# A change to a kernel

A Trainium2 kernel in raw Bass for eight cores. Each change is traced through the code before it is run; then its result is given, and at the end why.

## The inputs

From the reference program:

~~~python
kernel_name = 'mk_seq_preln_d1_jaxref_1024_203db6'
def setup_inputs(seed: int = 0):
    np.random.seed(seed)
    _w = jnp.asarray
    def _L0_attn_setup():
        import jax, jax.numpy as jnp
        import numpy as np
        from math import sqrt
        DIM = 1024
        RANK = 64
        B, T = (4, 4096)
        def _xavier(key, shape):
            fan_in, fan_out = (shape[1], shape[0])
            limit = sqrt(6.0 / (fan_in + fan_out))
            return jax.random.uniform(key, shape, jnp.float32, -limit, limit)
        key = jax.random.key(seed)
        kx, kq, kk, kv = jax.random.split(key, 4)
        return {'x': jax.random.normal(kx, (B, T, DIM), jnp.float32), 'Q': _xavier(kq, (RANK, DIM)), 'K': _xavier(kk, (RANK, DIM)), 'VO': _xavier(kv, (DIM, DIM))}
    _L0_attn_in = _L0_attn_setup()
    def _L0_ffn_setup():
        import jax, jax.numpy as jnp
        import numpy as np
        EPS = 1e-08
        key = jax.random.key(seed)
        kx, kw = jax.random.split(key)
        x = jax.random.normal(kx, (8, 4096, 1024), dtype=jnp.float32)
        weight = jax.random.normal(kw, (1024, 1024), dtype=jnp.float32) * (1.0 / np.sqrt(1024))
        return {'x': x, 'weight': weight}
    _L0_ffn_in = _L0_ffn_setup()
    _d = {
        "L0_attn_x": _L0_attn_in["x"],
        "L0_attn_Q": _L0_attn_in["Q"],
        "L0_attn_K": _L0_attn_in["K"],
        "L0_attn_VO": _L0_attn_in["VO"],
        "L0_ffn_weight": _L0_ffn_in["weight"],
    }
    _x0 = _d["L0_attn_x"]
    _d["L0_attn_x"] = jax.random.normal(jax.random.fold_in(jax.random.key(seed), 1), (4, 4096, 1024), dtype=_x0.dtype)
    del _x0
    return _d
~~~

## The kernel

This version passes the check below.

~~~python
import numpy as np
import concourse.bass as bass
import concourse.mybir as mybir
from concourse.bass_utils import run_bass_kernel_spmd
from contextlib import ExitStack
F32 = mybir.dt.float32
BF16 = mybir.dt.bfloat16
AX = mybir.AxisListType.X
AF = mybir.ActivationFunctionType
OP = mybir.AluOpType
D = 1024
R = 64
DC = 8
NT = 32
NQ = 16
NG = 8
NB = 4
NX = 10
MAGIC = 12582912.0
S1_EARLY = [(t, j) for j in range(NG) for t in range(4)]
S1_LEAD = [(t, j) for t in range(4, 8) for j in range(NG)]
S1_LATE = [(t, j) for t in range(8, NQ) for j in range(NG)]
S1_ALL = S1_EARLY + S1_LEAD + S1_LATE
S1_BANK = [(2, 3, 6, 7)[s % 4] for s in range(len(S1_EARLY))]
S1_BANK += [4 + s % 4 for s in range(len(S1_LEAD))] + [5 + s % 3 for s in range(len(S1_LATE))]
S1_END = {}
for s, (t, j) in enumerate(S1_ALL):
    S1_END[t // 4] = s + 1
S1_LAG = 7
def s1_bank_free(s):
    return max([u + 1 for u in range(s) if S1_BANK[u] == S1_BANK[s]], default=0)
S1_STEPS = [[] for _ in range(NT + 1)]
for s, (t, j) in enumerate(S1_EARLY):
    S1_STEPS[min(4 * j + 7 + t, NT)].append(s)
def kq_evicted(g):
    return 0 if g < 0 else g + 1 + min(g + 1, NB)
def share(n_items, first, last, slot):
    if not first <= slot <= last:
        return range(0)
    k, n = slot - first, last - first + 1
    return range(n_items * k // n, n_items * (k + 1) // n)
def st_share(n, slot):
    return share(NT, 16, 31, slot) if n == 0 else share(NT, 2, 31, slot)
VO_SLOT = {(t // 4 + 1) * 32 + 8 * (t % 4) + 1: t for t in range(NQ - 4)}
RS_SLOT = {k + 3: t for k, t in VO_SLOT.items()}
AT_SLOT = {k + 7: t for k, t in VO_SLOT.items()}
FF_SLOT = {k + 11: t for k, t in VO_SLOT.items()}
LAST = 32 * NB
WABS_SLOT = {8 + j // 2: (j - 1, j) for j in range(1, DC, 2)}
WTOT_SLOT = 12
WQ_SLOT = {16 + 2 * j: j for j in range(DC)}
TAIL = [("T", 11), ("F", 11), ("V", 12), ("V", 13), ("T", 12), ("V", 14), ("F", 12), ("T", 13), ("F", 13),
        ("V", 15), ("T", 14), ("F", 14), ("T", 15), ("F", 15)]
PAIRS = [(k, "V", t, 4) for k, t in VO_SLOT.items()] + [(k, "F", t, 4) for k, t in FF_SLOT.items() if k < LAST]
PAIRS = [x[1:] for x in sorted(PAIRS)]
PAIRS += [("F", 11, 4), ("V", 12, 2), ("V", 13, 0), ("V", 14, 4), ("F", 12, 2), ("F", 13, 0), ("V", 15, 2),
          ("F", 14, 4), ("F", 15, 0)]
PAIR_OF = {(kind, t): b for kind, t, b in PAIRS}
def pair_before(kind, t):
    at = [x[:2] for x in PAIRS].index((kind, t))
    same = [x[:2] for x in PAIRS[:at] if x[2] == PAIRS[at][2]]
    return same[-1] if same else None
def build_nc():
    nc = bass.Bass("TRN2", target_bir_lowering=False, dynamic_dma_scratch_size=4096)
    xb = nc.dram_tensor("xb", [128 * NT, D], F32, kind="ExternalInput").ap()
    kq = nc.dram_tensor("kq", [128, DC * 128], F32, kind="ExternalInput").ap()
    vo = nc.dram_tensor("vo", [D, D], F32, kind="ExternalInput").ap()
    wt = nc.dram_tensor("wt", [D, D], F32, kind="ExternalInput").ap()
    y = nc.dram_tensor("y", [128 * NQ, D], F32, kind="ExternalOutput").ap()
    es = ExitStack()
    with es:
        def sb(name, shape, dt=F32):
            return es.enter_context(nc.sbuf_tensor(name, shape, dt))
        def sem(name):
            return es.enter_context(nc.semaphore(name))
        xn = sb("xn", [128, NT * 1024], BF16)
        PT = [sb("PT0", [128, NT * 512], BF16), sb("PT1", [128, NT * 512], BF16)]
        VOc = sb("VOc", [128, DC * 1024], BF16)
        wq = sb("wq", [128, DC * 1024], BF16)
        xkT = sb("xkT", [66, NT * 128], BF16)
        xqT = sb("xqT", [66, NQ * 128], BF16)
        OT = [sb(f"OT{p}", [128, DC * 512], BF16) for p in range(2)]
        hx = [sb(f"hx{p}", [128, D]) for p in range(2)]
        hn = sb("hn", [128, D])
        aq = [sb(f"aq{p}", [128, D], BF16) for p in range(2)]
        aqT = sb("aqT", [128, D], BF16)
        KQT = sb("KQT", [128, DC * 128], BF16)
        ident = sb("ident", [128, 128], BF16)
        ones32 = sb("ones32", [128, 32], BF16)
        onesf = sb("onesf", [128, 128])
        sel = sb("sel", [128, 1])
        eps = sb("eps", [128, 1])
        mv = sb("mv", [128, 2 * NT])
        st6 = sb("st6", [128, 24])
        rstd = sb("rstd", [128, NT])
        lnv = sb("lnv", [128, NT])
        nmr = sb("nmr", [128, NT])
        pmax = sb("pmax", [128, NQ * NG])
        nm = sb("nm", [128, NQ])
        HL = sb("HL", [128, 2 * NQ], BF16)
        ssum = sb("ssum", [128, 512])
        rinv = sb("rinv", [128, NQ])
        asum8 = sb("asum8", [128, 8])
        wst = sb("wst", [128, 8])
        tst = sb("tst", [128, 8 * NQ])
        tst6 = sb("tst6", [128, 24])
        PT1f = PT[1][:].bitcast(F32)
        xs = [PT1f[:, 1024 * p:1024 * (p + 1)] for p in range(8)] + [hx[0][:], hx[1][:]]
        xnT = [PT[0][:, 8192 + 4096 * p:8192 + 4096 * (p + 1)] for p in range(2)]
        pb = [es.enter_context(nc.psum_tensor(f"pb{k}", [128, 512], F32)) for k in range(8)]
        pbh = [p[:].bitcast(BF16) for p in pb]
        d_kq, d_vo = sem("d_kq"), sem("d_vo")
        d_x = [sem(f"d_x{p}") for p in range(NX)]
        d_w = [sem(f"d_w{j}") for j in range(DC)]
        d_r = [sem(f"d_r{p}") for p in range(2)]
        d_o = [sem(f"d_o{p}") for p in range(2)]
        g_init, g_scaled, g_clip, g_xn = sem("g_init"), sem("g_scaled"), sem("g_clip"), sem("g_xn")
        v_seq = sem("v_seq")
        v_mv, v_nmr, v_s1 = sem("v_mv"), sem("v_nmr"), sem("v_s1")
        a_ln, a_rstd, a_xn, a_xT, a_kq = sem("a_ln"), sem("a_rstd"), sem("a_xn"), sem("a_xT"), sem("a_kq")
        t_xT, t_kq, t_s1 = sem("t_xT"), sem("t_kq"), sem("t_s1")
        v_HL, t_rows, v_rows = sem("v_HL"), sem("t_rows"), sem("v_rows")
        t_st, a_exp, t_pv, a_ot = sem("t_st"), sem("a_exp"), sem("t_pv"), sem("a_ot")
        t_sum, v_ss, t_sr, v_rinv = sem("t_sum"), sem("v_ss"), sem("t_sr"), sem("v_rinv")
        a_wabs, v_wsum, t_wtot, v_ws, a_wq = (sem("a_wabs"), sem("v_wsum"), sem("t_wtot"), sem("v_ws"),
                                              sem("a_wq"))
        t_vo, v_hop, v_mv2, a_ln2, a_rstd2 = sem("t_vo"), sem("v_hop"), sem("v_mv2"), sem("a_ln2"), sem("a_rstd2")
        v_aq, t_aT, a_aT, t_f, v_out = sem("v_aq"), sem("t_aT"), sem("a_aT"), sem("t_f"), sem("v_out")
        block = es.enter_context(nc.Block())
        @block.sync
        def _(e):
            for i in range(NT):
                if i >= NX:
                    e.wait_ge((a_xn, g_xn)[i % 2], (i - NX) // 2 + 1)
                e.dma_start(out=xs[i % NX], in_=xb[128 * i:128 * (i + 1), :]).then_inc(d_x[i % NX], 16)
            for j in (2, 3, 4, 5, 6, 7, 0, 1):
                e.wait_ge((a_xn, g_xn)[j % 2], ((NT - 1 - j) // NX * NX + j) // 2 + 1)
                e.dma_start(out=xs[j], in_=wt[128 * j:128 * (j + 1), :]).then_inc(d_w[j], 16)
            def load(t):
                if t >= 2:
                    e.wait_ge(d_o[t % 2], 16 * (t // 2))
                e.dma_start(out=hx[t % 2][:], in_=xb[128 * t:128 * (t + 1), :]).then_inc(d_r[t % 2], 16)
            load(0)
            load(1)
            for t in range(NQ):
                e.wait_ge(v_out, 2 * t + 2)
                e.dma_start(out=y[128 * t:128 * (t + 1), :], in_=hx[t % 2][:]).then_inc(d_o[t % 2], 16)
                if t + 2 < NQ:
                    load(t + 2)
            e.wait_ge(d_o[0], 16 * (NQ // 2))
            e.wait_ge(d_o[1], 16 * (NQ // 2))
        @block.gpsimd
        def _(e):
            e.dma_start(out=KQT[:], in_=kq[:]).then_inc(d_kq, 16)
            e.memset(ident[:], 0.0).then_inc(g_init, 1)
            e.wait_ge(g_init, 1)
            e.affine_select(out=ident[:], in_=ident[:], compare_op=OP.not_equal, fill=1.0,
                            base=0, pattern=[[-1, 128]], channel_multiplier=1).then_inc(g_init, 1)
            e.memset(ones32[:], 1.0).then_inc(g_init, 1)
            e.memset(onesf[:], 1.0).then_inc(g_init, 1)
            e.memset(sel[:], 1.0 / 32.0).then_inc(g_init, 1)
            e.memset(eps[:], 1e-5).then_inc(g_init, 1)
            e.wait_ge(g_init, 6)
            e.memset(xkT[64:66, :], 1.0).then_inc(g_init, 1)
            e.wait_ge(g_init, 7)
            e.memset(xqT[64:66, :], 0.0).then_inc(g_init, 1)
            for i in range(1, NT, 2):
                e.wait_ge(d_x[i % NX], 16 * (i // NX + 1))
                e.wait_ge(a_rstd, i // 2 + 1)
                e.tensor_scalar(out=xn[:, 1024 * i:1024 * (i + 1)], in0=xs[i % NX], scalar1=mv[:, 2 * i:2 * i + 1],
                                scalar2=rstd[:, i:i + 1], op0=OP.subtract, op1=OP.mult).then_inc(g_xn, 1)
            e.dma_start(out=VOc[:].rearrange("p (c f) -> p c f", f=1024),
                        in_=vo.rearrange("(c p) f -> p c f", p=128)).then_inc(d_vo, 16)
            e.wait_ge(v_ws, 1)
            for j in range(DC):
                e.tensor_scalar(out=xs[j], in0=xs[j], scalar1=wst[:, 2:3], scalar2=MAGIC,
                                op0=OP.mult, op1=OP.add).then_inc(g_scaled, 1)
                e.wait_ge(g_scaled, j + 1)
                e.tensor_scalar(out=xs[j], in0=xs[j], scalar1=MAGIC + 1.0, scalar2=MAGIC - 1.0,
                                op0=OP.min, op1=OP.max).then_inc(g_clip, 1)
        @block.vector
        def _(e):
            done = [0]
            def own(inst):
                done[0] += 1
                inst.then_inc(v_seq, 1)
            def settle():
                e.wait_ge(v_seq, done[0])
            def half_stats(i, eh):
                p = 12 * (i % 2) + 6 * eh
                own(e.bn_stats(out=st6[:, p:p + 6], in_=xs[i % NX][:, 512 * eh:512 * eh + 512]))
                return done[0]
            def aggregate(i, after):
                p = 12 * (i % 2)
                e.wait_ge(v_seq, after)
                e.bn_aggr(out=mv[:, 2 * i:2 * i + 2], in_=st6[:, p:p + 12]).then_inc(v_mv, 1)
            def shift(k):
                c = slice(2 * k, 2 * k + 2)
                e.wait_ge(a_rstd, k + 1)
                e.scalar_tensor_tensor(out=nmr[:, c], in0=mv[:, 4 * k:4 * k + 4].rearrange("p (t two) -> p t two", two=2)[:, :, 0],
                                       scalar=-1.0, in1=rstd[:, c], op0=OP.mult, op1=OP.mult).then_inc(v_nmr, 1)
            def s1_max(s):
                t, j = S1_ALL[s]
                e.wait_ge(t_s1, s + 1)
                e.reduce_max(out=pmax[:, NG * t + j:NG * t + j + 1], in_=pb[S1_BANK[s]][:], axis=AX).then_inc(v_s1, 1)
            def negmax(n):
                e.wait_ge(v_s1, S1_END[n])
                own(e.tensor_reduce(out=nm[:, 4 * n:4 * n + 4],
                                    in_=pmax[:, 4 * NG * n:4 * NG * (n + 1)].rearrange("p (t j) -> p t j", j=NG),
                                    axis=AX, op=OP.max, negate=True))
                hl = HL[:, 8 * n:8 * n + 8].rearrange("p (t two) -> p t two", two=2)
                settle()
                own(e.tensor_copy(out=hl[:, :, 0], in_=nm[:, 4 * n:4 * n + 4]))
                settle()
                e.tensor_tensor(out=hl[:, :, 1], in0=nm[:, 4 * n:4 * n + 4], in1=hl[:, :, 0],
                                op=OP.subtract).then_inc(v_HL, 1)
            def rows(n):
                e.wait_ge(t_rows, n + 1)
                e.tensor_copy(out=xqT[64:66, 512 * n:512 * n + 512], in_=pb[7][64:66, :]).then_inc(v_rows, 1)
            both = 0
            for i in range(NT):
                e.wait_ge(d_x[i % NX], 16 * (i // NX + 1))
                if i >= 2:
                    e.wait_ge(v_mv, i - 1)
                half_stats(i, 0)
                if i:
                    aggregate(i - 1, both)
                both = half_stats(i, 1)
                if i >= S1_LAG:
                    for s in S1_STEPS[i - S1_LAG]:
                        s1_max(s)
                if i >= 2 and i % 2 == 0:
                    shift((i - 2) // 2)
            aggregate(NT - 1, both)
            shift(NT // 2 - 1)
            for now in S1_STEPS[NT - S1_LAG:]:
                for s in now:
                    s1_max(s)
            negmax(0)
            rows(0)
            def weight_scale():
                e.wait_ge(a_wabs, DC)
                e.reduce_sum(out=wst[:, 0:1], in_=asum8[:], axis=AX).then_inc(v_wsum, 1)
                e.wait_ge(t_wtot, 1)
                own(e.tensor_scalar(out=wst[:, 1:2], in0=pb[4][:, 0:1], scalar1=1.0 / (D * D), scalar2=1e-8,
                                    op0=OP.mult, op1=OP.add))
                settle()
                own(e.reciprocal(out=wst[:, 2:3], in_=wst[:, 1:2]))
                e.tensor_scalar_mul(out=wst[:, 3:4], in0=wst[:, 1:2], scalar1=1.0 / 127.0).then_inc(v_ws, 1)
                settle()
            def row_sums(n):
                e.wait_ge(t_sum, n + 1)
                e.tensor_copy(out=ssum[:], in_=pb[7][:]).then_inc(v_ss, 1)
            def row_inv(n):
                e.wait_ge(t_sr, n + 1)
                e.reciprocal(out=rinv[:, 4 * n:4 * n + 4], in_=pb[7][:, 0:4]).then_inc(v_rinv, 1)
            def chain(t):
                p = t % 2
                s = tst[:, 8 * t:8 * t + 8]
                b = PAIR_OF["V", t]
                e.wait_ge(t_vo, t + 1)
                e.wait_ge(d_r[p], 16 * (t // 2 + 1))
                e.wait_ge(v_rinv, t // 4 + 1)
                for eh in range(2):
                    c = slice(512 * eh, 512 * eh + 512)
                    e.scalar_tensor_tensor(out=hx[p][:, c], in0=pb[b + eh][:], scalar=rinv[:, t:t + 1],
                                           in1=hx[p][:, c], op0=OP.mult, op1=OP.add).then_inc(v_hop, 1)
                for eh in range(2):
                    e.wait_ge(v_hop, 2 * t + eh + 1)
                    own(e.bn_stats(out=tst6[:, 12 * p + 6 * eh:12 * p + 6 * eh + 6],
                                   in_=hx[p][:, 512 * eh:512 * eh + 512]))
                settle()
                e.bn_aggr(out=s[:, 0:2], in_=tst6[:, 12 * p:12 * p + 12]).then_inc(v_mv2, 1)
                e.wait_ge(v_mv2, t + 1)
                own(e.tensor_scalar(out=hn[:], in0=hx[p][:], scalar1=s[:, 0:1], scalar2=None, op0=OP.subtract))
                settle()
                own(e.tensor_reduce(out=s[:, 2:3], in_=hn[:], axis=AX, op=OP.max, apply_absolute_value=True))
                settle()
                e.wait_ge(a_rstd2, t + 1)
                own(e.tensor_scalar(out=s[:, 4:5], in0=s[:, 2:3], scalar1=s[:, 3:4], scalar2=1e-8,
                                    op0=OP.mult, op1=OP.add))
                settle()
                own(e.reciprocal(out=s[:, 5:6], in_=s[:, 4:5]))
                settle()
                own(e.tensor_scalar(out=s[:, 6:7], in0=s[:, 5:6], scalar1=s[:, 3:4], scalar2=127.0,
                                    op0=OP.mult, op1=OP.mult))
                own(e.tensor_tensor(out=s[:, 7:8], in0=s[:, 4:5], in1=wst[:, 3:4], op=OP.mult))
                settle()
                own(e.tensor_scalar(out=hn[:], in0=hn[:], scalar1=s[:, 6:7], scalar2=MAGIC,
                                    op0=OP.mult, op1=OP.add))
                settle()
                if t >= 2:
                    e.wait_ge(t_aT, t - 1)
                e.tensor_scalar(out=aq[p][:], in0=hn[:], scalar1=MAGIC, scalar2=None,
                                op0=OP.subtract).then_inc(v_aq, 1)
            def out_rows(t):
                p = t % 2
                b = PAIR_OF["F", t]
                e.wait_ge(t_f, t + 1)
                for eh in range(2):
                    c = slice(512 * eh, 512 * eh + 512)
                    e.scalar_tensor_tensor(out=hx[p][:, c], in0=pb[b + eh][:], scalar=tst[:, 8 * t + 7:8 * t + 8],
                                           in1=hx[p][:, c], op0=OP.mult, op1=OP.add).then_inc(v_out, 1)
            for kb in range(NT):
                s1_max(S1_END[0] + kb)
            negmax(1)
            rows(1)
            for n in range(NB):
                for slot in range(8 if n == 0 else 0, 32):
                    k = 32 * n + slot
                    if n == 0:
                        for s in share(2 * NT, 10, 28, slot):
                            s1_max(S1_END[1] + s)
                        if slot == 29:
                            negmax(2)
                            negmax(3)
                        if slot == 31:
                            row_sums(0)
                    if k == WTOT_SLOT:
                        weight_scale()
                    if n >= 1 and slot == 0:
                        row_inv(n - 1)
                    if 1 <= n < 3 and slot == 1:
                        rows(n + 1)
                    if n >= 1 and slot == 4:
                        row_sums(n)
                    if k in VO_SLOT:
                        chain(VO_SLOT[k])
                    if k in FF_SLOT:
                        out_rows(FF_SLOT[k])
            row_inv(NB - 1)
            out_rows(11)
            chain(12)
            chain(13)
            out_rows(12)
            chain(14)
            out_rows(13)
            chain(15)
            out_rows(14)
            out_rows(15)
        @block.scalar
        def _(e):
            def rstd_of(k):
                c = slice(2 * k, 2 * k + 2)
                e.wait_ge(v_mv, 2 * k + 2)
                e.activation(out=lnv[:, c], in_=mv[:, 4 * k:4 * k + 4].rearrange("p (t two) -> p t two", two=2)[:, :, 1],
                             func=AF.Ln, bias=eps[:, 0:1]).then_inc(a_ln, 1)
                e.wait_ge(a_ln, k + 1)
                e.activation(out=rstd[:, c], in_=lnv[:, c], func=AF.Exp, scale=-0.5).then_inc(a_rstd, 1)
            def normalise(i):
                e.wait_ge(v_nmr, i // 2 + 1)
                e.activation(out=xn[:, 1024 * i:1024 * (i + 1)], in_=xs[i % NX], func=AF.Identity,
                             bias=nmr[:, i:i + 1], scale=rstd[:, i:i + 1]).then_inc(a_xn, 1)
            def evict_xT(i):
                g, r = divmod(i, 4)
                e.wait_ge(t_xT, i + 1)
                if g >= 2:
                    e.wait_ge(t_kq, g - 1)
                e.copy(out=xnT[g % 2].rearrange("p (c f) -> p c f", f=512)[:, :, 128 * r:128 * r + 128],
                       in_=pbh[4 + i % 2].rearrange("p (c f) -> p c f", f=128)).then_inc(a_xT, 1)
            def evict_kq(g):
                e.wait_ge(t_kq, g + 1)
                e.copy(out=xkT[0:64, 512 * g:512 * g + 512], in_=pb[g % 2][0:64, :]).then_inc(a_kq, 1)
                if g < NB:
                    e.mul(out=xqT[0:64, 512 * g:512 * g + 512], in_=pb[g % 2][64:128, :],
                          mul=1.0 / 32.0).then_inc(a_kq, 1)
            e.wait_ge(g_init, 8)
            rstd_of(0)
            for i in range(NT):
                if i % 2 == 0 and i + 2 < NT:
                    rstd_of(i // 2 + 1)
                if i % 2 == 0:
                    normalise(i)
                if i >= 2:
                    evict_xT(i - 2)
                if i >= 7 and i % 4 == 3:
                    evict_kq(i // 4 - 1)
            evict_xT(NT - 2)
            evict_xT(NT - 1)
            evict_kq(NG - 1)
            def exps(n, kb):
                e.wait_ge(t_st, NT * n + kb + 1)
                if n == 1 and kb % 4 == 0:
                    e.wait_ge(a_wq, kb // 4 + 1)
                if n >= 2 and kb == 0:
                    e.wait_ge(t_pv, DC * (n - 1))
                    e.wait_ge(t_sum, n - 1)
                e.activation(out=PT[n % 2][:, 512 * kb:512 * kb + 512], in_=pb[2 + kb % 2][:],
                             func=AF.Exp).then_inc(a_exp, 1)
            def evict_ot(n, c):
                e.wait_ge(t_pv, DC * n + c + 1)
                if n >= 2 and c == 0:
                    e.wait_ge(t_vo, 4 * (n - 1))
                e.copy(out=OT[n % 2][:, 512 * c:512 * c + 512], in_=pb[c % 2][:]).then_inc(a_ot, 1)
            def weight_abs(j):
                e.wait_ge(d_w[j], 16)
                if j:
                    e.wait_ge(a_wabs, j)
                e.activation(out=hn[:], in_=xs[j], func=AF.Abs, accum_out=asum8[:, j:j + 1]).then_inc(a_wabs, 1)
            def weight_quant(j):
                e.wait_ge(g_clip, j + 1)
                e.activation(out=wq[:, 1024 * j:1024 * (j + 1)], in_=xs[j], func=AF.Copy, bias=-MAGIC).then_inc(a_wq, 1)
            def rstd2(t):
                s = tst[:, 8 * t:8 * t + 8]
                e.wait_ge(v_mv2, t + 1)
                e.activation(out=s[:, 3:4], in_=s[:, 1:2], func=AF.Ln, bias=eps[:, 0:1]).then_inc(a_ln2, 1)
                e.wait_ge(a_ln2, t + 1)
                e.activation(out=s[:, 3:4], in_=s[:, 3:4], func=AF.Exp, scale=-0.5).then_inc(a_rstd2, 1)
            def evict_aT(t):
                e.wait_ge(t_aT, t + 1)
                if t:
                    e.wait_ge(t_f, t)
                e.copy(out=aqT[:], in_=pbh[6]).then_inc(a_aT, 1)
            for kb in range(NT):
                exps(0, kb)
            evict_ot(0, 0)
            evict_ot(0, 1)
            for n in range(NB):
                for slot in range(8 if n == 0 else 0, 32):
                    k = 32 * n + slot
                    if slot % 4 == 3:
                        evict_ot(n, slot // 4)
                    if k in WQ_SLOT:
                        weight_quant(WQ_SLOT[k])
                    if n + 1 < NB:
                        for kb in st_share(n, slot):
                            exps(n + 1, kb)
                    if k in WABS_SLOT:
                        for j in WABS_SLOT[k]:
                            weight_abs(j)
                    if k in RS_SLOT:
                        rstd2(RS_SLOT[k])
                    if k in AT_SLOT and k < LAST:
                        evict_aT(AT_SLOT[k])
            evict_aT(11)
            rstd2(12)
            rstd2(13)
            evict_aT(12)
            rstd2(14)
            evict_aT(13)
            rstd2(15)
            evict_aT(14)
            evict_aT(15)
        @block.tensor
        def _(e):
            def xpose(i):
                e.wait_ge((a_xn, g_xn)[i % 2], i // 2 + 1)
                if i >= 2:
                    e.wait_ge(a_xT, i - 1)
                for j in range(DC):
                    last = e.transpose(pbh[4 + i % 2][:, 128 * j:128 * j + 128],
                                       xn[:, 1024 * i + 128 * j:1024 * i + 128 * j + 128], ident[:])
                last.then_inc(t_xT, 1)
            def project(g):
                e.wait_ge(a_xT, 4 * g + 4)
                if g >= 2:
                    e.wait_ge(a_kq, kq_evicted(g - 2))
                for c in range(DC):
                    last = e.matmul(pb[g % 2][:], KQT[:, 128 * c:128 * c + 128], xnT[g % 2][:, 512 * c:512 * c + 512],
                                    start=(c == 0), stop=(c == DC - 1))
                last.then_inc(t_kq, 1)
            def s1(s):
                t, j = S1_ALL[s]
                e.wait_ge(a_kq, kq_evicted(max(t // 4, j)))
                if s1_bank_free(s):
                    e.wait_ge(v_s1, s1_bank_free(s))
                e.matmul(pb[S1_BANK[s]][:], xqT[0:66, 128 * t:128 * t + 128], xkT[0:66, 512 * j:512 * j + 512],
                         start=True, stop=True).then_inc(t_s1, 1)
            def rows(n):
                e.wait_ge(v_HL, n + 1)
                if n >= 2:
                    e.wait_ge(v_rinv, n - 1)
                for r in range(4):
                    t = 4 * n + r
                    last = e.matmul(pb[7][64:66, 128 * r:128 * r + 128], HL[:, 2 * t:2 * t + 2], ident[:],
                                    start=True, stop=True)
                last.then_inc(t_rows, 1)
            def st(n, kb):
                e.wait_ge(v_rows, n + 1)
                if NT * n + kb >= 2:
                    e.wait_ge(a_exp, NT * n + kb - 1)
                else:
                    e.wait_ge(v_s1, max(u + 1 for u in range(len(S1_EARLY)) if S1_BANK[u] == 2 + kb))
                e.matmul(pb[2 + kb % 2][:], xkT[0:66, 128 * kb:128 * kb + 128], xqT[0:66, 512 * n:512 * n + 512],
                         start=True, stop=True).then_inc(t_st, 1)
            def pv(n, c, kb):
                if kb == 0 and DC * n + c >= 2:
                    e.wait_ge(a_ot, DC * n + c - 1)
                if c < 1:
                    e.wait_ge(a_exp, NT * n + kb + 1)
                last = e.matmul(pb[c % 2][:], xn[:, 1024 * kb + 128 * c:1024 * kb + 128 * c + 128],
                                PT[n % 2][:, 512 * kb:512 * kb + 512], start=(kb == 0), stop=(kb == NT - 1))
                if kb == NT - 1:
                    last.then_inc(t_pv, 1)
            def sums(n):
                if n == 0:
                    e.wait_ge(v_s1, len(S1_ALL))
                elif n < 3:
                    e.wait_ge(v_rows, n + 2)
                else:
                    e.wait_ge(v_rinv, n)
                for r in range(8):
                    for q in range(4):
                        last = e.matmul(pb[7][32 * q:32 * q + 32, :], ones32[:],
                                        PT[n % 2][:, 512 * (4 * r + q):512 * (4 * r + q) + 512],
                                        start=(r == 0), stop=(r == 7))
                last.then_inc(t_sum, 1)
            def sum_rows(n):
                e.wait_ge(v_ss, n + 1)
                for r in range(4):
                    last = e.matmul(pb[7][:, r:r + 1], ssum[:, 128 * r:128 * r + 128], sel[:], start=True, stop=True)
                last.then_inc(t_sr, 1)
            def pair_free(kind, t):
                prev = pair_before(kind, t)
                if prev is None:
                    e.wait_ge(v_ws, 1)
                elif prev[0] == "V":
                    e.wait_ge(v_hop, 2 * prev[1] + 2)
                else:
                    e.wait_ge(v_out, 2 * prev[1] + 2)
            def proj_out(t):
                n, r = divmod(t, 4)
                b = PAIR_OF["V", t]
                pair_free("V", t)
                if t == 0:
                    e.wait_ge(d_vo, 16)
                for c in range(DC):
                    e.wait_ge(a_ot, DC * n + c + 1)
                    for eh in range(2):
                        last = e.matmul(pb[b + eh][:], OT[n % 2][:, 512 * c + 128 * r:512 * c + 128 * r + 128],
                                        VOc[:, 1024 * c + 512 * eh:1024 * c + 512 * eh + 512],
                                        start=(c == 0), stop=(c == DC - 1))
                last.then_inc(t_vo, 1)
            def apose(t):
                e.wait_ge(v_aq, t + 1)
                if t:
                    e.wait_ge(a_aT, t)
                for j in range(DC):
                    last = e.transpose(pbh[6][:, 128 * j:128 * j + 128], aq[t % 2][:, 128 * j:128 * j + 128], ident[:])
                last.then_inc(t_aT, 1)
            def ffn(t):
                b = PAIR_OF["F", t]
                e.wait_ge(a_aT, t + 1)
                if t == 0:
                    e.wait_ge(a_wq, DC)
                pair_free("F", t)
                for j in range(DC):
                    for oh in range(2):
                        last = e.matmul(pb[b + oh][:], aqT[:, 128 * j:128 * j + 128],
                                        wq[:, 1024 * j + 512 * oh:1024 * j + 512 * oh + 512],
                                        start=(j == 0), stop=(j == DC - 1))
                last.then_inc(t_f, 1)
            e.wait_ge(g_init, 8)
            e.wait_ge(d_kq, 16)
            for i in range(NT):
                xpose(i)
                if i >= 5 and i % 4 == 1:
                    project(i // 4 - 1)
                for s in S1_STEPS[i]:
                    s1(s)
            project(NG - 1)
            for s in S1_STEPS[NT]:
                s1(s)
            rows(0)
            st(0, 0)
            st(0, 1)
            for kb in range(NT):
                pv(0, 0, kb)
                pv(0, 1, kb)
                if kb + 2 < NT:
                    st(0, kb + 2)
                s1(S1_END[0] + kb)
            for n in range(NB):
                for slot in range(8 if n == 0 else 0, 32):
                    k = 32 * n + slot
                    now = share(2 * NT, 10, 28, slot) if n == 0 else range(0)
                    for kb in range(8):
                        pv(n, slot // 4, 8 * (slot % 4) + kb)
                        if kb % 2 == 1 and kb // 2 < len(now):
                            s1(S1_END[1] + now[kb // 2])
                    if n == 0:
                        if slot == 9:
                            rows(1)
                            e.wait_ge(v_rows, 2)
                        if slot == 31:
                            sums(0)
                    if k == WTOT_SLOT:
                        e.wait_ge(v_wsum, 1)
                        e.matmul(pb[4][:, 0:1], onesf[:], wst[:, 0:1], start=True, stop=True).then_inc(t_wtot, 1)
                    if n >= 1 and slot == 0:
                        sum_rows(n - 1)
                    if 1 <= n < 3 and slot == 1:
                        rows(n + 1)
                    if n >= 1 and slot == 4:
                        sums(n)
                    if n + 1 < NB:
                        for kb in st_share(n, slot):
                            st(n + 1, kb)
                    if k in VO_SLOT:
                        proj_out(VO_SLOT[k])
                    if k in AT_SLOT:
                        apose(AT_SLOT[k])
                    if k in FF_SLOT:
                        ffn(FF_SLOT[k])
            sum_rows(NB - 1)
            for kind, t in TAIL:
                if kind == "V":
                    proj_out(t)
                elif kind == "T":
                    apose(t)
                else:
                    ffn(t)
    return nc
_NC_CACHE = {}
def get_nc():
    if "nc" not in _NC_CACHE:
        _NC_CACHE["nc"] = build_nc()
    return _NC_CACHE["nc"]
def kernel(L0_attn_x, L0_attn_Q, L0_attn_K, L0_attn_VO, L0_ffn_weight):
    x = np.ascontiguousarray(np.asarray(L0_attn_x, dtype=np.float32))
    q = np.asarray(L0_attn_Q, dtype=np.float32)
    k = np.asarray(L0_attn_K, dtype=np.float32)
    vo = np.ascontiguousarray(np.asarray(L0_attn_VO, dtype=np.float32))
    wt = np.ascontiguousarray(np.asarray(L0_ffn_weight, dtype=np.float32).T)
    kq = np.concatenate([k, q], axis=0).T.reshape(DC, 128, 128)
    kq = np.ascontiguousarray(kq.transpose(1, 0, 2).reshape(128, DC * 128))
    nc = get_nc()
    in_maps = []
    for c in range(8):
        b, h = c // 2, c % 2
        xb = np.ascontiguousarray(
            np.concatenate([x[b, 2048 * h:2048 * (h + 1)],
                            x[b, 2048 * (1 - h):2048 * (2 - h)]], axis=0))
        in_maps.append({"xb": xb, "kq": kq, "vo": vo, "wt": wt})
    res = run_bass_kernel_spmd(nc, in_maps, core_ids=list(range(8)))
    out = np.empty((4, 4096, 1024), dtype=np.float32)
    for c in range(8):
        b, h = c // 2, c % 2
        out[b, 2048 * h:2048 * (h + 1)] = res.results[c]["y"]
    return out
~~~

## The check

Each version is built for the chip and then run in the instruction-level simulator with its race detector on. The run must end, and the outputs must be finite and agree with the reference within bounds. A version can fail by a data race, a semaphore race, a deadlock, NaN or inf, wrong values, a read of memory that it has not written, or a refusal by the build. The simulator fills memory that was never written with NaN and refuses most reads of bytes that still belong to an earlier tile. The race detector takes semaphore waits and drains, with what follows from them, as order. Queue order serves between TensorE's matmuls and transposes, except in the row-tile case below; on another engine it does not order a compute instruction's write after an earlier compute instruction's read, whatever the distance. It also counts as data races, when nothing orders them, two engines on one PSUM bank and 32-partition quadrant, reads included; two matmuls from different row tiles of one tiling mode into one bank and quadrant; and two Pool instructions in which different Q7 cores both read or both write the same 16 partitions, the cores being counted from each operand's start partition. A wait on an engine's compute instruction covers its earlier compute instructions. Most reads of SBUF or PSUM bytes last written under another tensor's name are refused, padding included.

## Change 1, to the kernel above

~~~diff
--- before.py
+++ after.py
@@ -90,6 +90,7 @@
         onesf = sb("onesf", [128, 128])
         sel = sb("sel", [128, 1])
         eps = sb("eps", [128, 1])
+        first = sb("first", [128, 1])
         mv = sb("mv", [128, 2 * NT])
         st6 = sb("st6", [128, 24])
         rstd = sb("rstd", [128, NT])
@@ -151,7 +152,6 @@
             e.wait_ge(d_o[1], 16 * (NQ // 2))
         @block.gpsimd
         def _(e):
-            e.dma_start(out=KQT[:], in_=kq[:]).then_inc(d_kq, 16)
             e.memset(ident[:], 0.0).then_inc(g_init, 1)
             e.wait_ge(g_init, 1)
             e.affine_select(out=ident[:], in_=ident[:], compare_op=OP.not_equal, fill=1.0,
@@ -164,6 +164,8 @@
             e.memset(xkT[64:66, :], 1.0).then_inc(g_init, 1)
             e.wait_ge(g_init, 7)
             e.memset(xqT[64:66, :], 0.0).then_inc(g_init, 1)
+            e.dma_start(out=KQT[:], in_=kq[:]).then_inc(d_kq, 16)
+            e.wait_ge(g_init, 8)
             for i in range(1, NT, 2):
                 e.wait_ge(d_x[i % NX], 16 * (i // NX + 1))
                 e.wait_ge(a_rstd, i // 2 + 1)
@@ -223,13 +225,17 @@
                 if i >= 2:
                     e.wait_ge(v_mv, i - 1)
                 half_stats(i, 0)
-                if i:
+                if i > 4:
                     aggregate(i - 1, both)
                 both = half_stats(i, 1)
+                if i < 4:
+                    aggregate(i, both)
+                if i == 1:
+                    shift(0)
                 if i >= S1_LAG:
                     for s in S1_STEPS[i - S1_LAG]:
                         s1_max(s)
-                if i >= 2 and i % 2 == 0:
+                if i >= 4 and i % 2 == 0:
                     shift((i - 2) // 2)
             aggregate(NT - 1, both)
             shift(NT // 2 - 1)
@@ -364,7 +370,8 @@
                 if g < NB:
                     e.mul(out=xqT[0:64, 512 * g:512 * g + 512], in_=pb[g % 2][64:128, :],
                           mul=1.0 / 32.0).then_inc(a_kq, 1)
-            e.wait_ge(g_init, 8)
+            e.wait_ge(g_init, 6)
+            e.activation(out=first[:], in_=eps[:], func=AF.Ln, bias=eps[:, 0:1])
             rstd_of(0)
             for i in range(NT):
                 if i % 2 == 0 and i + 2 < NT:
@@ -550,10 +557,12 @@
                                         wq[:, 1024 * j + 512 * oh:1024 * j + 512 * oh + 512],
                                         start=(j == 0), stop=(j == DC - 1))
                 last.then_inc(t_f, 1)
-            e.wait_ge(g_init, 8)
-            e.wait_ge(d_kq, 16)
+            e.wait_ge(g_init, 2)
             for i in range(NT):
                 xpose(i)
+                if i == 5:
+                    e.wait_ge(d_kq, 16)
+                    e.wait_ge(g_init, 8)
                 if i >= 5 and i % 4 == 1:
                     project(i // 4 - 1)
                 for s in S1_STEPS[i]:
~~~

### Trace

1. Hunks in order.
 - `first = sb("first", [128, 1])`: a new fp32 SBUF tensor, 4 bytes per partition.
 - Pool: the `KQT` load (`d_kq`) moves from the head to after the last init memset, and a new `e.wait_ge(g_init, 8)` precedes the `xn` loop.
 - Vector: `aggregate` and `shift` are re-timed for the first trips (`st6`, `mv`, `nmr`, `v_seq`, `v_mv`, `v_nmr`).
 - Scalar: the head wait drops from `g_init` 8 to 6, and a Ln activation from `eps` into `first` is added.
 - Tensor: the head waits become `g_init >= 2`. The `d_kq` and `g_init >= 8` waits move to trip 5, after `xpose(5)`.

2. Space. The large tensors in bytes per partition: `xn` 65536, `PT` 65536, `VOc`+`wq` 32768, `xkT`+`xqT` 12288, `OT` 16384, `hx` 8192, `hn` 4096, `aq` 4096, `aqT`+`KQT` 4096. These sum to 212992. The small ones add `ident` 256, `ones32` 64, `onesf` 512, `sel`/`eps` 8, `mv` 256, `st6` 96, three of 128, `pmax` 512, `nm`/`HL` 128, `ssum` 2048, `rinv` 64, and 672 for the last four, so 217992. The Trainium skill gives 224 KiB = 229376 active per partition; less the kernel's own 4096 of scratch that is 225280. About 7 KiB is spare, and 4 bytes (or a padded 32) fit. The later tensors keep 4-byte alignment.

3. Pool: is the moved load still legal and timely? `KQT` is read only by `project`, first at trip 5, and `e.wait_ge(d_kq, 16)` stands ahead of that call. `KQT` is not touched by any memset, and its DMA was not ordered against them before either, having no shared bytes.

4. Pool neighbours. `memset(xqT[64:66, :])` starts at partition 64, so its core numbering differs from that of the full-partition `tensor_scalar` into `xn`. Formerly `a_rstd` implied the scalar engine's wait on 8; that chain now gives only 6. Does anything still separate them? The added `e.wait_ge(g_init, 8)` on Pool does, directly. The earlier waits at 6 and 7 between the memsets remain. The wait is on Pool's own earlier increments, all already issued, so it cannot block.

5. Vector, first trips.
 - i=0: halves give `v_seq` 1 and 2; the `i > 4` test is false; `aggregate(0, 2)` gives `v_mv` 1.
 - i=1: halves give 3 and 4; `aggregate(1, 4)` gives `v_mv` 2; then `shift(0)` waits `a_rstd >= 1`.
 - i=2: needs `v_mv >= 1`, aggregates 2, giving 3. The old shift condition `i >= 2` is now `i >= 4`, so no second `shift(0)`.
 - i=3: needs 2, aggregates 3, giving 4.
 - i=4: needs 3, no aggregate on either test; `shift(1)`.
 - i=5: needs 4; after `half_stats(5, 0)` comes `aggregate(4, both)` with `both` = 10, the second half of tile 4; `v_mv` 5.
 - i=6: needs 5; `aggregate(5)`, `v_mv` 6; `shift(2)`.

6. Is tile 4 skipped or doubled? `i < 4` covers tiles 0 to 3 at once, `i > 4` covers 4 to 30 one trip late, and the tail does 31. That is 32 increments in tile order. The shifts are 0 at i=1, 1 to 14 at i=4, 6, ..., 30, and 15 at the end: sixteen, in order, so `v_nmr >= i // 2 + 1` keeps its meaning.

7. `st6` reuse. Trip i writes half i%2, last read by the aggregate of i-2, and `e.wait_ge(v_mv, i - 1)` demands exactly that aggregate. At i=5 it demands 4, which means tile 3 is aggregated. At i=6 it demands 5, which means tile 4 is, done in trip 5. Each aggregate waits for `v_seq` of the tile's second half, which also covers the first.

8. Could the blocking `shift(0)` form a cycle? It needs `a_rstd` 1. Scalar waits `g_init` 6, runs the new activation, then `rstd_of(0)` needs `v_mv` 2, issued just before the shift. No cycle. `shift(1)` at i=4 needs `a_rstd` 2, hence `v_mv` 4, reached at i=3; scalar issues `rstd_of(1)` before `normalise(0)`. `rstd_of(2)` needs `v_mv` 6, reached in trip 6 before `shift(2)`. In a middle trip, i=20, `aggregate(19)` gives 20 and `shift(9)` needs `a_rstd` 10, hence `v_mv` 20: satisfied, with the timing of the old code. The tail supplies 32 for `rstd_of(15)`. The ten initial `xs` loads need no release, so trips 0 to 9 have their data.

9. `shift` reads `mv` and `rstd`. `a_rstd >= k+1` follows from scalar having waited `v_mv >= 2k+2`, so the same-engine read of `mv` is ordered by semaphore, which matters because the Trainium skill warns that Vector's drain is no such fence.

10. Scalar at 6. `eps` is the sixth increment; Pool increments arrive in its instruction order and a wait covers earlier ones. The new activation reads `eps` as input and as a `[128,1]` bias: Ln(2e-5), finite. `first` is written once and read nowhere, so a missing increment leaves nothing unordered. Do scalar writes meet the memsets of increments 7 and 8? `evict_kq` writes partitions 0:64 of `xkT` and `xqT`; the memsets write 64:66. No bytes are shared.

11. Tensor at 2. `xpose(0)` to `xpose(5)` read `ident`, finished by the `affine_select` that is increment 2, and `xn`, covered by `a_xn` or `g_xn`. Banks 4 and 5 are fresh, and reuse waits `a_xT`. What used 8? `s1` reads rows 64:66, but its earliest step is `min(4*0+7+0, NT)` = 7, past trip 5. `ones32`, `onesf` and `sel` are read later still. Vector's `rows(n)` overwrites `xqT[64:66]` after `t_rows`, which follows the tensor engine's wait on 8 at trip 5, so its write-after-write against the memset stays ordered.

12. `xs` refills wait `a_xn` or `g_xn` of the tile ten back; those imply `v_nmr` or `a_rstd`, hence `v_mv` and both statistics reads of the tile. The retiming leaves this intact.

13. Weighing: no fault was found. The riskiest access is Pool's full-partition write of `xn` after the partition-64 memset, once the scalar wait fell to 6; Pool's new `e.wait_ge(g_init, 8)` closes it. Next is the split aggregation around tile 4, whose counts come out at 32 and 16. The forecast is a pass.

Verdict before the run: it passes the check (chance of passing: 93 in 100).

### Result

The version passed the check.

## Why change 1 passed

A near version failed with a data race:

~~~text
RaceCondition: Serialization hazard (Pool instruction with Q7 core 0 writing SBUF partitions 64-79 then Pool instruction with Q7 core 4 writing SBUF partitions 64-79): the earlier instruction is Pool instruction #12 and engine Pool is only synchronized with Pool instructions through #11 when the current instruction issues; two Q7 cores both reading, or both writing, the same 16 SBUF partitions at the same time can corrupt data and hang the Pool engine (seen on trn2 hardware). Make the Pool engine wait for the earlier instruction's completion before it issues the current one.
Earlier instruction:
[cut]
~~~

From that version to this one:

~~~diff
--- before.py
+++ after.py
@@ -166,4 +166,5 @@
             e.memset(xqT[64:66, :], 0.0).then_inc(g_init, 1)
             e.dma_start(out=KQT[:], in_=kq[:]).then_inc(d_kq, 16)
+            e.wait_ge(g_init, 8)
             for i in range(1, NT, 2):
                 e.wait_ge(d_x[i % NX], 16 * (i // NX + 1))
~~~

The place most easily broken is Pool's `xqT` memset followed by the first `xn` `tensor_scalar`. Counted from the start partition, `e.memset(xqT[64:66, :], 0.0)` puts Q7 core 0 on partitions 64-79, while the full-partition write of `xn` puts core 4 there. The message states the rule: two cores both writing the same 16 partitions must be separated by Pool waiting for the earlier instruction.

Before the change, Pool's `e.wait_ge(a_rstd, i // 2 + 1)` gave that order indirectly, because the scalar engine began with `e.wait_ge(g_init, 8)`. The change lowers that to 6, so `a_rstd` no longer covers the eighth increment. The added `e.wait_ge(g_init, 8)` on Pool restores the order directly.

The near version differs only by that line, and its message says Pool "is only synchronized with Pool instructions through #11" while the earlier instruction is #12. That fits Pool's own `e.wait_ge(g_init, 7)`, which reaches only the `xkT` memset. The message's listing is cut, but the printed code leaves one pair: of Pool's compute instructions only the `xkT` and `xqT` memsets start at partition 64, the wait on 7 covers the first of them, and the next full-partition Pool write is the first `xn` `tensor_scalar`.

The Trainium skill also says consecutive Pool instructions are no barrier between Q7 cores. The re-timed aggregation stays sound: 32 `v_mv` increments and 16 shifts, both in order.

The trace in hindsight. The forecast was right. Step 4 decided it: it noticed that `a_rstd` now carries only a wait on 6 and closed the gap with Pool's new wait on 8; the near version's failure confirms that this line is needed. The pass settles, for the checker, the doubts over the split aggregation around tile 4, the `shift(0)` wait and the lowered head waits on scalar and tensor. No step rested on left-out lines. Behaviour on a chip: not run.

To carry over. When a head wait on one engine is lowered, check which other engine relied on it indirectly. Here Pool's order between a memset starting at partition 64 and a full-partition write came only through `a_rstd`, so it needed Pool's own wait.
